# A change to a kernel

A Trainium2 kernel in raw Bass. Each change is traced through the code before it is run; then its result is given, and at the end why.

## The inputs

From the reference program:

~~~python
kernel_name = 'mk_rec_standalone_d1_rec_r8_24cf80'
~~~

The reference program's inputs, by name, type and shape:

~~~text
r_target_item: int32 [256, 2]
r_hist_item: int32 [256, 200, 2]
r_neg_hist_item: int32 [256, 200, 2]
r_hist_valid_lens: int32 [256]
r_sparse_feature: int32 [256, 8]
L0_rec_dense_feature: float32 [256, 16]
L0_rec_emb: float32 [12500, 32]
L0_rec_gru_wih: float32 [192, 64]
L0_rec_gru_whh: float32 [192, 64]
L0_rec_gru_bih: float32 [192]
L0_rec_gru_bhh: float32 [192]
L0_rec_augru_wih: float32 [192, 64]
L0_rec_augru_whh: float32 [192, 64]
L0_rec_augru_bih: float32 [192]
L0_rec_augru_bhh: float32 [192]
L0_rec_att_w1: float32 [256, 64]
L0_rec_att_b1: float32 [64]
L0_rec_att_w2: float32 [64, 16]
L0_rec_att_b2: float32 [16]
L0_rec_att_w3: float32 [16, 1]
L0_rec_att_b3: float32 [1]
L0_rec_bn_gamma: float32 [336]
L0_rec_bn_beta: float32 [336]
L0_rec_dnn_w1: float32 [336, 256]
L0_rec_dnn_b1: float32 [256]
L0_rec_dnn_w2: float32 [256, 128]
L0_rec_dnn_b2: float32 [128]
L0_rec_out_w: float32 [128, 1]
L0_rec_out_b: float32 [1]
~~~

## The kernel

This version passes the check below. Parts that the changes do not touch are left out, as marked.

~~~python
from contextlib import ExitStack
from itertools import count
from dataclasses import dataclass, replace
import concourse.bass as bass
from concourse import mybir
F32 = mybir.dt.float32
BF16 = mybir.dt.bfloat16
I32 = mybir.dt.int32
U32 = mybir.dt.uint32
ALU = mybir.AluOpType
ACT = mybir.ActivationFunctionType
AX = mybir.AxisListType
B, T, E, V = 256, 200, 32, 12500
D = 2 * E
HALF = D
# ... lines 16 to 23 left out
S = B // NG
UN = 8
BODIES = T // UN
# ... lines 27 to 34 left out
GG, AA, AG = 0, 1, 2
@dataclass(frozen=True)
class Phase:
    modes: tuple
    aug: bool
    att: int
    query: int
    att_before: int
    query_before: int
    first: tuple = ()
    second: tuple = ()
    reset: tuple = ()
    soft: int = -1
    turns: tuple = (1, 4)
    name: str = ""
    @property
    def width(self):
        return S * len(self.modes)
    @property
    def plain(self):
        return self.modes == (AA, AA)
    @property
    def parts(self):
        if len(self.modes) == 2 and self.modes[0] == self.modes[1]:
# ... lines 59 to 70 stand in the diff
MIX_3 = Phase((AG, AG), True, 2 * S, 2, 2 * S, 2, first=("x3",), second=("x4",))
SOFT_3 = Phase((AG, AG), True, S, 2, 2 * S, 2, first=("x4",), reset=((1, 1),), soft=2, turns=(2, 4))
MIX_4 = Phase((AG, AA), True, S, 2, S, 2, first=("x4",))
SOFT_4 = Phase((AA, AA), True, 0, 2, S, 2, reset=((1, 0),), soft=3)
REST = Phase((AA, AA), True, 0, 0, 0, 0)
def build_dien(nc, lens_row, lens_col, ints, dense, emb, gate_w, gate_b, att_w1, att_b1, att_w2, att_b2,
               att_w3, att_b3, bn_par, w1, b1, w2, b2, out_w, out_b, out):
    ctx = ExitStack()
    with ctx:
# ... lines 80 to 87 left out
        fetched = sb("fetched", [P, 8, 2, D])
# ... lines 89 to 112 left out
        slot_no = sb("slot_no", [D, T])
# ... lines 114 to 125 left out
        part_col = sb("part_col", [P, 4, E])
# ... lines 127 to 129 left out
        pick = sb("pick", [P, 4, 2 * P], BF16)
# ... lines 131 to 136 left out
        ab3 = sb("ab3", [D, 1])
        target = sb("target", [P, 2, D])
        query = sb("query", [P, 4, S])
        hq = sb("hq", [P, 4, S])
        qh = sb("qh", [P, 2, 4 * S])
        att1 = sb("att1", [P, 4 * S])
        att2 = sb("att2", [P, 4 * S])
# ... lines 144 to 157 left out
        keep_t = sb("keep_t", [P, P])
        state = sb("state", [P, UN, P])
        sparse = sb("sparse", [P, 2, NSP * E])
        dense_sb = sb("dense_sb", [P, 2, ND])
        late = ringf[:, 0:8 * B].rearrange("p (k n) -> p k n", n=B)
        feat = [late[:, 0, :], late[:, 1, :], sb("feat2", [P, B])[:, :]]
# ... lines 164 to 166 left out
        mv = sb("mv", [P, 3, 2])
# ... lines 168 to 204 left out
        s_turned = {k: sem(f"s_turned_{k}") for k in ("x1", "x2", "x3", "x4")}
        s_filed = {k: sem(f"s_filed_{k}") for k in ("x1", "x2", "x3", "x4")}
# ... lines 207 to 214 left out
        s_setup = sem("s_setup")
# ... lines 216 to 262 left out
        v_ok = sem("v_ok")
        def limited(value, low, high):
            return value if isinstance(value, int) else value.with_bounds(min_val=low, max_val=high)
        class Plan:
            def __init__(self, eng):
                eng.wait_ge(s_bounds, 1)
                n = [eng.value_load(ends_i[0:1, g:g + 1], min_val=0, max_val=T) for g in range(NG)]
                n1 = larger(eng, "n1", (n[0] + (UN - 1)) >> 3, 9, 9, BODIES)
                n2, n3, n4 = [larger(eng, f"n{g + 1}", (n[g] + (UN - 1)) >> 3, 1, 1, BODIES) for g in range(1, NG)]
                s2 = larger(eng, "s2a", n1 * 2 - n2 * 2, (n1 + 4) >> 1, 6, 2 * BODIES)
                self.s2 = smaller(eng, "s2", s2, n1 - 3, 6, BODIES - 3)
                self.before = larger(eng, "before", self.s2 - 1, 5, 5, BODIES - 4)
                e2 = larger(eng, "e2", self.s2 + n2, n1 + 3, 12, 2 * BODIES)
                e3 = larger(eng, "e3", n1 - 1 + n3, e2 + 2, 14, 2 * BODIES + 2)
                e4 = larger(eng, "e4", e2 + 1 + n4, e3 + 2, 16, 3 * BODIES + 1)
                self.e = [n1, e2, e3, e4]
                end = larger(eng, "end_a", n1 * 2 + 1, e2 + 1 + n2, 13, 4 * BODIES)
                end = larger(eng, "end_b", end, e3 + 1 + n3, 13, 4 * BODIES)
                self.end = larger(eng, "end", end, e4 + 1 + n4, 13, 4 * BODIES)
        def run(eng, plan, one):
            e = plan.e
            def loop(phase, low, high):
# ... lines 285 to 291 stand in the diff
            one(WIDE_1, eng.snap(e[0] - 1), SOFT_1)
            one(SOFT_1, e[0], MIX_2)
            loop(MIX_2, e[0] + 1, e[1] - 1)
            one(MIX_2_LAST, eng.snap(e[1] - 1))
            one(SOFT_2, e[1])
            loop(MIX_3, e[1] + 1, e[2])
            one(SOFT_3, e[2], MIX_4)
            loop(MIX_4, e[2] + 1, e[3])
            one(SOFT_4, e[3], REST)
            loop(REST, e[3] + 1, plan.end)
        def since(eng, plan, phase, body, g):
            known = {(SOFT_1, 0): 0, (SOFT_2, 1): 0, (SOFT_3, 2): 0, (SOFT_4, 3): 0}.get((phase, g))
            if known is not None:
                return known
            return larger(eng, f"since{g}", body - plan.e[g], 1, 1, 4 * BODIES)
        def has_bias(phase, u):
            return phase.plain and not (phase is SOFT_4 and u < 2)
        def bias(mode, g):
            return bias_col[:, 4 * mode + g:4 * mode + g + 1]
        def slot_of(eng, name, body):
            if isinstance(body, int):
                return body % RING * RB
            return held(eng, name, (body & (RING - 1)) * RB, 0, (RING - 1) * RB)
        def ticks(slot, tick, n, width):
            flat = ringf[:, bass.ds(limited(slot + tick * P, 0, (RING * UN - n) * P), n * P)]
# ... lines 317 to 319 left out
        def scores_of(eng, g, plan):
            k = (0, 1, 2, 1)[g]
            start = [0, plan.s2, plan.e[0] - 1, plan.e[1] + 1][g]
            first = UN if g == 0 else held(eng, "scores_at", start * UN + UN, UN, 52 * UN)
            return k, first
        block = ctx.enter_context(nc.Block())
        @block.sync
        def _(sp):
# ... lines 328 to 331 left out
            sp.dma_start(gw[0:D, 12:18, :], gate_w[0:D, 6:12, :]).then_inc(s_weights, 16)
            sp.dma_start(gw[D:P, 12:18, :], gate_w[D:P, 0:6, :]).then_inc(s_weights, 16)
            sp.dma_start(gb_col[:, 0:12], gate_b).then_inc(s_weights, 16)
            sp.dma_start(gb_col[0:D, 12:18], gate_b[0:D, 6:12]).then_inc(s_weights, 16)
            sp.dma_start(gb_col[D:P, 12:18], gate_b[D:P, 0:6]).then_inc(s_weights, 16)
# ... lines 337 to 357 left out
            starts = [0, plan.s2, sp.snap(plan.e[0] - 1), sp.snap(plan.e[1] + 1)]
            sp.wait_ge(s_nought, 1)
            sp.wait_ge(s_filed["x1"], 2)
# ... lines 361 to 369 left out
            def rows_of(g, nxt):
                return held(sp, f"first{g}", (nxt - plan.e[g] - 1) * UN, 0, ROWS - UN)
            def load_att(g, first, at, landed):
                half, blk = aug_at[g]
                src = att_dram[g, bass.ds(first, UN), :].rearrange("(a t) d -> a t d", a=1)
                sp.dma_start(mult[half * D:(half + 1) * D, bass.ds(at, UN), blk * S:(blk + 1) * S],
                             src.to_broadcast([D, UN, S])).then_inc(landed, 16)
            def interest_slots(groups, body):
                return [slot_of(sp, f"keep{g}", body + plan.e[g] + 1 - starts[g]) for g in groups]
            def keep_interests(groups, slots, low, landed):
                for g, slot in zip(groups, slots):
                    half, blk = gru_at[g]
                    to_half, to_blk = aug_at[g]
# ... lines 383 to 389 stand in the diff
            attended = {MIX_2: 1, MIX_2_LAST: 1, SOFT_2: 2, MIX_3: 2, SOFT_3: 3, MIX_4: 3, SOFT_4: 4, REST: 4}
            e = plan.e
            def one(phase, body, nxt=None):
                base = body * UN if isinstance(body, int) else sp.snap(body * UN)
                at, firsts, loads = None, [], 0
                if phase.aug:
                    loads = attended[phase] - (1 if phase.soft >= 0 else 0)
                    seen = held(sp, "seen", since(sp, plan, phase, body, loads - 1) * (16 * loads), 16, 64 * 100)
                if phase.aug or phase.soft >= 0:
                    at = held(sp, "at", ((body + 1) & 1) * UN, 0, UN)
                    firsts = [rows_of(g, body + 1) for g in range(loads)]
                if phase.soft >= 0:
                    firsts.append(0)
                groups = groups_in.get(phase, ())
                slots = interest_slots(groups, body)
                if loads:
                    k = len(firsts) - 1
                    sp.wait_ge(state_ok, base + 1)
                    sp.wait_ge(s_bc[loads - 1], seen)
                    for g in range(loads):
                        load_att(g, firsts[g], at, s_bc[k])
                if groups:
                    sp.wait_ge(state_ok, base + 5)
                    keep_interests(groups, slots, 0, s_low)
                if phase.soft >= 0:
                    save_att(phase.soft)
                    load_att(phase.soft, 0, at, s_bc[phase.soft])
                if groups:
                    sp.wait_ge(state_ok, base + 9)
                    keep_interests(groups, slots, 4, s_high)
            run(sp, plan, one)
# ... lines 421 to 427 left out
        def _(pool):
# ... lines 429 to 445 left out
            def entry_of(uses, unit):
                return unit * 4 if isinstance(unit, int) else held(pool, "entry", unit * 4, 0, TABLE - 4 * len(uses))
            def stage(uses, g, at):
                f, n = uses[0][0], len(uses)
                for k, use in uses:
# ... lines 451 to 454 left out
            def fetch(f):
                for k in range(2):
                    for i in range(2):
                        gather(fetched[:, f, k, i * E:(i + 1) * E],
# ... lines 459 to 467 left out
            for c in range(2):
                for f in range(2):
                    gather(target[:, c, f * E:(f + 1) * E], misc_idx[:, c, f:f + 1]).then_inc(s_target, 16)
# ... lines 471 to 474 left out
            def sequence(phase, body):
                sets = phase.first + phase.second
                if phase is MIX_2_LAST:
                    sets += ("x4",)
                elif phase is SOFT_2:
                    sets = ("x3",)
                out = []
                for key in sets:
# ... lines 483 to 493 stand in the diff
                    if key == "x3a":
                        out += [(((4, 1),), 2, larger(pool, "none", body - e[0], 0, 0, 1), "x3", 0)]
                    if key == "x3" and phase is WIDE_1:
                        own = larger(pool, "own", body - e[0], 1, 1, 2)
                        out += [(((5, 1),), 2, own, "x3", 0), (((4, 2),), 2, 2, "x3", 1), (((5, 2),), 2, 3, "x3", 2)]
                    elif key == "x3":
                        n = since(pool, plan, phase, body, 0) + 2
                        unit = n * 2
                        if phase is SOFT_1:
                            unit = larger(pool, "third", (body - e[0] + 2) * 2, 4, 4, 6)
                        out += [(((4, n + 1), (5, n + 1)), 2, unit, "x3", n + 1)]
                    if key == "x4":
                        if phase is MIX_2_LAST:
                            n, unit = 0, larger(pool, "none", body - e[1], 0, 0, 1)
                        else:
                            n = since(pool, plan, phase, body, 1)
                            unit = n * 2
                        out += [(((6, n + 1), (7, n + 1)), 3, unit, "x4", n)]
                return out
            entry = (SOFT_3,)
            def one(phase, body, nxt=None):
                seq = sequence(phase, body)
                if not seq:
                    return
                if phase in entry:
# ... lines 519 to 525 stand in the diff
                    if not (isinstance(free, int) and free == 0):
                        pool.wait_ge(s_turned[key], free)
                    f, use = uses[0]
                    pool.wait_ge(s_stage[f], use)
                    next_uses, next_g, unit = (seq[k + 1] if k + 1 < len(seq) else ahead)[:3]
                    entry_at = entry_of(next_uses, unit)
                    same = uses[0][0] == next_uses[0][0]
                    for n in range(len(uses)):
                        if n == len(uses) - 1 and not same:
                            stage(next_uses, next_g, entry_at)
                        fetch(uses[n][0])
                    if same:
                        stage(next_uses, next_g, entry_at)
            run(pool, plan, one)
            for c in range(2):
                for f in range(NSP):
                    gather(sparse[:, c, f * E:(f + 1) * E], misc_idx[:, c, 2 + f:3 + f]).then_inc(s_sparse, 16)
        @block.tensor
        def _(pe):
# ... lines 545 to 562 left out
            def turn(keys, second, phase, body, n0, n1):
                at = 2 * P if second else 0
                for key in keys:
                    use, units = use_of(key, phase, body, n0, n1)
# ... lines 567 to 570 left out
                        at += P
                    last.then_inc(s_turned[key[0:2]], 1)
            def turn_own():
                pe.wait_ge(s_filed["x3"], 2)
                pe.wait_ge(s_pair[5], 64)
                nc.tensor.transpose(turn_bank[:, 0:P], fetched[:, 5, :, :].rearrange("p k d -> p (k d)"),
                                    ident[:, :]).then_inc(s_turned["x3"], 1)
# ... lines 578 to 591 stand in the diff
                    return n0 + 3, ((4, n0 + 3), (5, n0 + 3))
                return n1 + 1, ((6, n1 + 1), (7, n1 + 1))
            def begin_with_bias(to, g, n):
                k = {R_: 0, Z_: 1, N_: 2}[g]
                mm(to[:, 0:n * 2 * P], bias_t[:, :], pick[:, k:k + n, :].rearrange("p k d -> p (k d)"), start=True,
                   stop=True, skip_group_check=True)
            def seed(to, phase, g, x_of):
# ... lines 599 to 616 left out
            def pair_of_states(p, width):
                two = state[:, 2 * p:2 * p + 2, :]
                return two.rearrange("p t c -> p (t c)") if width == P else two[:, :, 0:width]
            def att_layer1(p, width, m):
# ... lines 621 to 623 left out
                mm(bank_1[:, 0:2 * width], aw1[:, 3, :], qh[:, p % 2, 0:2 * width], start=False,
                   stop=True).then_inc(s_l1, 1)
            def att_layer2(p, width, m):
                pe.wait_ge(s_a1, m + 1)
                mm(bank_2[:, 0:2 * width], aw2[:, p, :], att1[:, 0:2 * width], start=p == 0, stop=p == 3,
                   skip_group_check=True).then_inc(s_l2, 1)
            def att_layer3(width, body1):
                pe.wait_ge(s_a2, body1)
                for k in range(2 * width // P):
                    last = mm(bank_2[:, 4 * S + 8 * k:4 * S + 8 * (k + 1)], att2[:, k * P:(k + 1) * P], aw3[:, :],
                              start=k == 0, stop=True, skip_group_check=True)
                last.then_inc(s_l3, 1)
            def att_turn(g):
                pe.wait_ge(s_prob, g + 1)
                nc.tensor.transpose(turn_bank[:, 0:S], prob[:, 0:P], ident[0:S, 0:S])
                nc.tensor.transpose(turn_bank[0:T - P, S:2 * S], prob[:, P:T], ident[0:S, 0:S]).then_inc(s_pt, 1)
            def keep_busy(n):
                for _ in range(n):
                    mm(bank_1[:, 0:P], ident[:, :], ident[:, :], start=True, stop=True)
# ... lines 643 to 656 stand in the diff
            def target_queries():
                pe.wait_ge(s_target, 64)
                pe.wait_ge(s_feat, 1)
                nc.tensor.transpose(bank_1[:, 0:P], target[:, :, :].rearrange("p c d -> p (c d)"),
                                    ident[:, :]).then_inc(s_query, 1)
                pe.wait_ge(s_qcopy, 5)
                mm(bank_2[:, 0:4 * S], aw1[:, 0, :], query[:, :, :].rearrange("p k d -> p (k d)"), start=True,
# ... lines 664 to 672 stand in the diff
                    pe.wait_ge(s_filed["x2"], body * 2 + n0 * 2)
                if phase in (MIX_3, SOFT_3):
                    pe.wait_ge(s_filed["x4"], n1 * 2)
# ... lines 676 to 682 stand in the diff
                nxt = nxt or phase
                base = body * UN if isinstance(body, int) else pe.snap(body * UN)
                sets = phase.first + phase.second
                n0 = n1 = None
                for u in range(UN):
                    q, t1 = u // 2 % 2, base + (u + 1)
                    w = phase.width
                    if u == 5 and phase.soft >= 0:
                        first_filed(phase, body, n0, n1)
                        if phase.soft == 3:
                            pe.wait_ge(s_ptc, 3)
                    pe.wait_ge(keep_ok, t1)
                    add_state(bank_r, 0, phase, u, lambda mode: minus_r[:, mode, :], keep_t)
# ... lines 696 to 699 left out
                    h = state[:, (u + UN - 1) % UN, :]
# ... lines 701 to 705 left out
                    if u == 2 and phase.att_before:
                        att_layer3(phase.att_before, body + 1)
                    if u % 2 == 0:
                        width = phase.att_before if u == 0 else phase.att
                        if u == 2 and phase is ALONE_FIRST:
# ... lines 711 to 716 left out
                        if u == 0:
                            here = 0 if phase is ALONE_FIRST else slot.copy()
                            if "x3" in sets or phase in (MIX_2, MIX_2_LAST):
                                n0 = -1 if phase is WIDE_1 else since(pe, plan, phase, body, 0)
                            if "x4" in sets:
                                n1 = since(pe, plan, phase, body, 1)
                            filed_before(phase, body, n0, n1)
# ... lines 724 to 726 left out
                        if phase is WIDE_1 and u in (2, 4):
                            pe.wait_ge(s_filed["x3"], 2 + u // 2)
                        if u == UN - 2:
                            first_filed(phase, body, n0, n1)
                            if phase is MIX_3:
                                pe.wait_ge(s_filed["x4"], n1 * 2 + 1)
                            if phase is ALONE_LAST:
                                pe.wait_ge(s_filed["x3"], 1)
# ... lines 735 to 737 left out
                    else:
                        width = phase.att_before if u == 1 else phase.att
# ... lines 740 to 742 left out
                        if width and u < UN - 1:
                            if u == 3 and phase.att_before:
# ... lines 745 to 749 left out
                    if u in (3, 4) and phase is SOFT_4:
                        keep_busy(3 * u - 7)
                    if u == 0 and phase is ALONE_FIRST:
                        target_queries()
                    if u == 1 and phase is ALONE_FIRST:
                        pe.wait_ge(s_parts, 1)
                        nc.tensor.transpose(bank_1[:, P:2 * P], part_col[:, :, :].rearrange("p k d -> p (k d)"),
                                            ident[:, :]).then_inc(s_partt, 1)
                    if u == 0 and phase is WIDE_1:
                        turn_own()
                    if u == phase.turns[0] and phase.first:
                        if phase is WIDE_1:
                            pe.wait_ge(s_filed["x3"], 4)
                        if phase in copied:
                            pe.wait_ge(s_ptc, copied[phase])
                        turn(phase.first, False, phase, body, n0, n1)
                    if u == phase.turns[1] and phase.second:
                        first_filed(phase, body, n0, n1)
                        turn(phase.second, True, phase, body, n0, n1)
                    if u == 5 and phase.soft >= 0:
                        att_turn(phase.soft)
            def one_and_sparse(phase, body, nxt=None):
                one(phase, body, nxt)
                if phase is SOFT_4:
# ... lines 774 to 780 left out
            for k, rows_ in enumerate((P, P, D + ND)):
# ... lines 782 to 800 left out
        def _(act):
# ... lines 802 to 816 left out
            A(feat[2][D:D + ND, :], bank_2[0:ND, 0:B], ACT.Copy).then_inc(s_feat, 1)
# ... lines 818 to 824 left out
            s2x2 = act.snap(plan.s2 * 2)
            def file_pair(g, at, slot, q):
                half, blk = gru_at[g]
                src = turn_bank[q * D:(q + 1) * D, at:at + 2 * P].rearrange("p (w e j) -> p w e j", w=2, e=2)
                dst = ringf[half * D:(half + 1) * D, bass.ds(slot, RB)]
                dst = dst.rearrange("p (w q e c) -> p w q e c", w=2, q=2, e=2)[:, :, q, :, blk * S:(blk + 1) * S]
                return A(dst, src, ACT.Copy)
            def file_one(g, at, slot, q):
                half, blk = gru_at[g]
                src = turn_bank[q * D:(q + 1) * D, at:at + P].rearrange("p (e j) -> p e j", e=2)
                dst = ringf[half * D:(half + 1) * D, bass.ds(slot, RB // 2)]
                dst = dst.rearrange("p (q e c) -> p q e c", q=2, e=2)[:, q, :, blk * S:(blk + 1) * S]
                return A(dst, src, ACT.Copy)
            act.wait_ge(s_turned["x1"], 1)
            for q in range(2):
                file_pair(0, 0, 0, q).then_inc(s_filed["x1"], 1)
            def target_copies():
                act.wait_ge(s_query, 1)
                for half, k, c, e_ in ((0, 0, 0, 0), (1, 0, 0, 1), (1, 1, 1, 0), (1, 2, 1, 1), (1, 3, 1, 0)):
                    A(query[half * D:(half + 1) * D, k, :], bank_1[c * D:(c + 1) * D, e_ * S:(e_ + 1) * S],
                      ACT.Copy).then_inc(s_qcopy, 1)
            def unit_slot(name, unit):
                return held(act, name, ((s2x2 + unit) & (2 * RING - 1)) * (RB // 2), 0, (2 * RING - 1) * (RB // 2))
            def file_set(keys, second, q, phase, body, then, n0, n1):
                at = 2 * P if second else 0
                for key in keys:
                    if key == "x1":
# ... lines 852 to 866 stand in the diff
                    if key == "x3a":
                        act.wait_ge(s_turned["x3"], 1)
                        file_one(2, at, then, q).then_inc(s_filed["x3"], 1)
                        at -= P
                    if key == "x3":
                        act.wait_ge(s_turned["x3"], n0 + 4)
                        file_pair(2, at, then, q).then_inc(s_filed["x3"], 1)
                    if key == "x4":
                        act.wait_ge(s_turned["x4"], n1 + 1)
                        file_pair(3, at, then, q).then_inc(s_filed["x4"], 1)
                    at += 2 * P
            def att_relu1(width, m):
                act.wait_ge(s_l1q, m)
                act.wait_ge(s_l2, m)
                A(att1[:, 0:2 * width], bank_1[:, 0:2 * width], ACT.Relu).then_inc(s_a1, 1)
            def att_relu2(width, seen):
                act.wait_ge(s_l2, seen)
                A(att2[:, 0:2 * width], bank_2[:, 0:2 * width], ACT.Relu, bias=ab2[:, :]).then_inc(s_a2, 1)
            def exps(g):
                k, first = scores_of(act, g, plan)
                act.wait_ge(s_max, g + 1)
                A(prob[:, :], score[:, k, bass.ds(first, T)], ACT.Exp, bias=smx[:, :],
# ... lines 889 to 908 left out
            def one(phase, body, nxt=None):
                base = body * UN if isinstance(body, int) else act.snap(body * UN)
                sets = phase.first + phase.second
                then = n0 = n1 = None
                w = phase.width
                if phase is WIDE_1:
                    own = act.snap(slot_of(act, "own", body) + RB // 2)
                for u in range(UN):
                    q, t1 = u // 2 % 2, base + (u + 1)
                    lo = u % 2 * w
                    act.wait_ge(r_mm, t1)
                    by_tanh = phase.soft >= 0 and u in (3, 4)
                    biased = has_bias(phase, u)
                    gate(r_t, phase, bank_r, lo, R_, by_tanh, biased).then_inc(r_ok, 1)
                    act.wait_ge(z_mm, t1)
                    gate(z_t, phase, bank_z[q], lo, Z_, by_tanh, biased).then_inc(z_ok, 1)
                    if u % 2:
                        width = phase.att_before if u == 1 else phase.att
                        if width:
                            att_relu1(width, body * 4 + (u // 2 + 1))
                    act.wait_ge(pre_ok, t1)
                    A(n_t[:, 0:w], bank_n[q][:, lo:lo + w], ACT.Tanh).then_inc(n_ok, 1)
                    if u == 0 and phase is ALONE_FIRST:
                        target_copies()
                    if u == 1 and phase.att_before:
                        att_relu2(phase.att_before, body * 4 + 2)
                    if u == 1:
                        then = slot_of(act, "then", body + 1)
                        if "x3" in sets or phase is MIX_2:
                            n0 = -1 if phase is WIDE_1 else since(act, plan, phase, body, 0)
                        if "x4" in sets:
                            n1 = since(act, plan, phase, body, 1)
                    if u in (0, 1) and phase is WIDE_1:
                        act.wait_ge(s_turned["x3"], 2)
                        file_one(2, 0, own, u).then_inc(s_filed["x3"], 1)
                    if u - phase.turns[0] in (1, 2):
                        file_set(phase.first, False, u - phase.turns[0] - 1, phase, body, then, n0, n1)
                    if u - phase.turns[1] in (1, 2):
                        file_set(phase.second, True, u - phase.turns[1] - 1, phase, body, then, n0, n1)
                    if u == 2 and phase.soft >= 0:
                        A(table_call[:, :], iota_p[:, :], ACT.Exp, scale=0.0)
                    if u == 3 and phase.soft >= 0:
                        exps(phase.soft)
                    if u == 4 and phase.soft >= 0:
                        load_gate_functions()
            run(act, plan, one)
            A(table_call[:, :], iota_p[:, :], ACT.Sqrt)
            act.wait_ge(s_var, 1)
            A(std[:, :], mv[:, :, 1], ACT.Sqrt).then_inc(s_std, 1)
# ... lines 958 to 963 left out
        def _(dve):
            v = nc.vector
            linked = [0]
            def link(ins):
                linked[0] += 1
                ins.then_inc(s_dve, 1)
                dve.wait_ge(s_dve, linked[0])
# ... lines 971 to 973 left out
            link(v.tensor_scalar(lcol_i[:, :], lcol_i[:, :], 0.0, float(T), ALU.max, ALU.min))
            v.scalar_tensor_tensor(key_row, lrow_i, float(B), iota_b, ALU.mult, ALU.add)
            v.tensor_scalar(key_col[:, 0:1], iota_p[:, :], 0.0, None, ALU.add)
            link(v.tensor_scalar(key_col[:, 1:2], iota_p[:, :], float(P), None, ALU.add))
            link(v.scalar_tensor_tensor(key_col[:, :], lcol_i[:, :], float(B), key_col[:, :], ALU.mult, ALU.add))
            for k in range(2):
                link(v.tensor_scalar(above, key_row, key_col[:, k:k + 1], None, ALU.is_gt))
                link(v.reduce_sum(rank[:, k:k + 1], above, AX.X))
            for k in range(2):
                v.tensor_scalar(perm2[:, k, :], pos2, rank[:, k:k + 1], None, ALU.is_equal)
            dve.wait_ge(s_raw, 16)
            link(v.tensor_scalar(rows[:, :, :], raw[:, :, :], -float(V), float(V - 1), ALU.max, ALU.min))
            at = IDX + MISC - 1
            v.tensor_copy(rows[:, 0, at:at + 1], lcol_i[:, 0:1])
            v.tensor_copy(rows[:, 1, at:at + 1], lcol_i[:, 1:2]).then_inc(s_perm, 1)
            for k in range(2):
# ... lines 990 to 999 stand in the diff
                for e in range(2):
                    half = slice(e * S, (e + 1) * S)
                    own = src[half, 0:IDX].rearrange("p (k two f) -> p k two f", two=2, f=2)[:, :, e, :]
                    to = wrap[half, g, :].rearrange("p (k f) -> p k f", f=2)
                    last = v.tensor_scalar(to, own, 0.0, float(V), ALU.is_lt, ALU.mult)
                link(last)
# ... lines 1006 to 1013 left out
                link(v.tensor_scalar(wrap_misc[half, c, :], src[half, IDX:IDX + 2 + NSP], 0.0, float(V), ALU.is_lt,
# ... lines 1015 to 1022 left out
            for k in (Z_, 3 + Z_):
                v.tensor_scalar(gw[:, k, :], gw[:, k, :], -1.0, None, ALU.mult)
                v.tensor_scalar(gw[D:P, 12 + k, :], gw[D:P, 12 + k, :], -1.0, None, ALU.mult)
# ... lines 1026 to 1028 left out
                                gb_col[:, 6 * k + 3:6 * k + 5], ALU.add)
                v.tensor_copy(bias_col[:, 4 * k + 2:4 * k + 3], gb_col[:, 6 * k + 2:6 * k + 3])
                last = v.tensor_copy(bias_col[:, 4 * k + 3:4 * k + 4], gb_col[:, 6 * k + 5:6 * k + 6])
            link(last)
            link(v.tensor_scalar(bias_col[:, Z_:Z_ + 1], bias_col[:, Z_:Z_ + 1], -1.0, None, ALU.mult))
            z = 4 * AG + Z_
            link(v.tensor_scalar(bias_col[D:P, z:z + 1], bias_col[D:P, z:z + 1], -1.0, None, ALU.mult))
# ... lines 1036 to 1049 stand in the diff
                v.memset(v_t[:, k:k + 1], 0.0).then_inc(free, 1)
            v.memset(z_t[:, :], 0.0).then_inc(s_setup, 1)
# ... lines 1052 to 1057 stand in the diff
                    last = v.tensor_copy(part_col[:, :, part], part_b[:, :])
                    if part < 2:
                        link(last)
                        link(v.tensor_tensor(left_b[:, :], left, part_col[:, :, part], ALU.subtract))
                        left = left_b[:, :]
                last.then_inc(s_parts, 1)
            def query_part():
# ... lines 1065 to 1075 left out
            def att_query(k, width, p):
                v.tensor_tensor(pair_view(qh[:, p % 2, 0:2 * width], width), twice(query, k, width),
                                state[:, 2 * p:2 * p + 2, 0:width], ALU.mult).then_inc(s_qh, 1)
# ... lines 1079 to 1082 left out
            def file_scores(width, body):
                dve.wait_ge(s_l3, body + 1)
                at = limited(body * UN, 0, 80 * UN)
# ... lines 1086 to 1096 left out
            def score_max(g):
                k, first = scores_of(dve, g, plan)
                x = score[:, k, bass.ds(first, T)]
                dve.wait_ge(s_sc, e[g] + 1)
                link(v.scalar_tensor_tensor(x, x, ab3[:, :], prob[:, :], ALU.add, ALU.add))
                link(v.reduce_max(smx[:, :], x, AX.X))
                v.tensor_scalar(smx[:, :], smx[:, :], -1.0, None, ALU.mult).then_inc(s_max, 1)
            def masks(g):
                link(v.tensor_scalar(mask[:, :], slot_no[:, :], len_f[:, g:g + 1], None, ALU.is_lt))
                link(v.tensor_scalar(prob[:, :], mask[:, :], 1.0, MASKED, ALU.subtract, ALU.mult))
            def normalise(g):
                dve.wait_ge(s_exp, g + 1)
                link(v.reciprocal(ssum[:, :], ssum[:, :]))
# ... lines 1110 to 1115 left out
            attended = {MIX_2: 1, MIX_2_LAST: 1, SOFT_2: 1, MIX_3: 2, SOFT_3: 2, MIX_4: 3, SOFT_4: 3, REST: 4}
            flip = Kept(dve, "flip", 0, UN * P)
            shares = Kept(dve, "shares", 0, 4 * BODIES * UN)
            landed = Kept(dve, "landed", 16, 64 * 100)
            def one(phase, body, nxt=None):
                base = body * UN if isinstance(body, int) else dve.snap(body * UN)
# ... lines 1122 to 1124 left out
                for u in range(UN):
                    q, t1 = u // 2 % 2, base + (u + 1)
                    lo, hn = u % 2 * w, 4 * S + u % 2 * w
                    before, after = state[:, (u + UN - 1) % UN, 0:w], state[:, u, 0:w]
# ... lines 1129 to 1151 left out
                    if phase.aug:
                        a1 = begun + (u + 1)
                        share = az_t[:, :]
                        v.tensor_tensor(share, z_t[:, :], multf[:, bass.ds(limited(flip_now + u * P, 0, (2 * UN - 1) * P), P)],
                                        ALU.mult).then_inc(az_ok, 1)
                        dve.wait_ge(az_ok, a1)
                    clear = phase.reset if u == UN - 1 else ()
                    last = v.scalar_tensor_tensor(keep_t[:, 0:w], share, -1.0, before, ALU.add, ALU.mult)
                    for half, blk in clear:
                        link(last)
                        last = v.memset(keep_t[half * D:(half + 1) * D, blk * S:(blk + 1) * S], 0.0)
                    last.then_inc(keep_ok, 1)
                    kept = 1 if phase.width == S or phase is WIDE_1 else 17
                    if u == 0 and phase is not REST:
                        dve.wait_ge(s_low, base * 4 + kept)
                    if u == UN // 2 and phase is not REST:
# ... lines 1168 to 1170 left out
                    for half, blk in clear:
                        link(last)
                        last = v.memset(v_t[half * D:(half + 1) * D, blk * S:(blk + 1) * S], 0.0)
# ... lines 1174 to 1176 left out
                    v.tensor_tensor(after, v_t[:, 0:w], keep_t[:, 0:w], ALU.subtract).then_inc(state_ok, 1)
                    if u % 2 == 0:
                        width, k = (phase.att_before, phase.query_before) if u == 0 else (phase.att, phase.query)
                        if width:
                            att_add_query(k, width, body * 4 + (u // 2 + 1))
                    elif phase.att:
                        dve.wait_ge(state_ok, t1 + 1)
                        att_query(phase.query, phase.att, u // 2)
                    if u == 0 and phase is ALONE_FIRST:
                        bias_parts()
                    if u == 1 and phase is ALONE_FIRST:
                        query_part()
                    if u == 0 and phase.soft >= 0:
                        masks(phase.soft)
                    if u == 2 and phase.att_before:
                        file_scores(phase.att_before, body)
                    if u == 2 and phase.soft >= 0:
                        score_max(phase.soft)
                    if u == 4 and phase.soft >= 0:
                        normalise(phase.soft)
                    if u == 5 and phase.soft >= 0:
                        copy_turned(phase.soft)
                    if u == 5 and (phase.aug or phase is SOFT_1):
                        k = attended.get(phase, 0) - (1 if phase.soft < 0 else 0)
                        flip.set(((body + 1) & 1) * (UN * P))
                        shares.set(larger(dve, "gone", body - e[0], 0, 0, 4 * BODIES) * UN)
# ... lines 1203 to 1221 left out
            v.tensor_scalar(mv[:, :, 1], mv[:, :, 1], BN_EPS, None, ALU.add).then_inc(s_var, 1)
# ... lines 1223 to 1236 left out
        self.eng, self.low, self.high = eng, low, high
        self.register = eng.alloc_register(f"{name}_{next(SERIAL)}")
        self.set(low)
        self.value = bass.RuntimeValue.of_register_unchecked(self.register, min_val=low, max_val=high)
# ... lines 1241 to 1247 left out
    return bass.RuntimeValue.of_register_unchecked(out, min_val=low, max_val=high)
def larger(eng, name, a, b, low, high):
    out = eng.alloc_register(f"{name}_{next(SERIAL)}")
    eng.reg_alu(out, eng.to_reg(a), eng.to_reg(b), ALU.max)
    return bass.RuntimeValue.of_register_unchecked(out, min_val=low, max_val=high)
def smaller(eng, name, a, b, low, high):
    out = eng.alloc_register(f"{name}_{next(SERIAL)}")
    eng.reg_alu(out, eng.to_reg(a), eng.to_reg(b), ALU.min)
    return bass.RuntimeValue.of_register_unchecked(out, min_val=low, max_val=high)
# ... lines 1257 to 1321 left out
~~~

## The check

Each version is built for the chip and then run in the instruction-level simulator with its race detector on. The run must end, and the outputs must be finite and agree with the reference within bounds. A version can fail by a data race, a semaphore race, a deadlock, NaN or inf, wrong values, a read of memory that it has not written, or a refusal by the build. The simulator fills memory that was never written with NaN and refuses most reads of bytes that still belong to an earlier tile. The race detector takes semaphore waits and drains, with what follows from them, as order. Queue order serves between TensorE's matmuls and transposes, except in the row-tile case below; on another engine it does not order a compute instruction's write after an earlier compute instruction's read, whatever the distance. It also counts as data races, when nothing orders them, two engines on one PSUM bank and 32-partition quadrant, reads included; two matmuls from different row tiles of one tiling mode into one bank and quadrant; and two Pool instructions in which different Q7 cores both read or both write the same 16 partitions, the cores being counted from each operand's start partition. A wait on an engine's compute instruction covers its earlier compute instructions. Most reads of SBUF or PSUM bytes last written under another tensor's name are refused, padding included.

## Change 1, to the kernel above

~~~diff
--- before.py
+++ after.py
@@ -59,12 +59,13 @@
             return ((self.modes[0], 0, 2 * S),)
         return tuple((m, k * S, S) for k, m in enumerate(self.modes))
 ALONE = Phase((GG,), False, S, 0, S, 0, first=("x1",), second=("x2",))
-ALONE_FIRST = replace(ALONE, att_before=0, second=("x22",))
+ALONE_FIRST = replace(ALONE, att_before=0, second=())
+ALONE_SECOND = replace(ALONE, second=("x22",), name="second")
 ALONE_RESET = replace(ALONE, reset=((1, 0),), second=("x22",))
 ALONE_BOTH = replace(ALONE, name="both")
 ALONE_LAST = replace(ALONE, second=("x3a", "x2"))
 WIDE_1 = Phase((GG, GG), False, 2 * S, 0, S, 0, first=("x3",), second=("x2",), turns=(3, 5))
-SOFT_1 = Phase((GG, GG), False, 2 * S, 0, 2 * S, 0, first=("x3",), reset=((0, 0),), soft=0)
+SOFT_1 = Phase((GG, GG), False, 2 * S, 0, 2 * S, 0, first=("x3", "x2"), reset=((0, 0),), soft=0)
 MIX_2 = Phase((AG, AG), True, 2 * S, 0, 2 * S, 0, first=("x3",), second=("x22",))
 MIX_2_LAST = replace(MIX_2, second=())
 SOFT_2 = Phase((AG, AG), True, 2 * S, 2, 2 * S, 0, first=("x3", "x4"), reset=((0, 1), (1, 0)), soft=1)
@@ -285,7 +286,8 @@
                 with eng.Fori(0, high - low) as i:
                     one(phase, eng.snap(limited(low + i, 0, 4 * BODIES)))
             one(ALONE_FIRST, 0)
-            loop(ALONE, 1, plan.before)
+            one(ALONE_SECOND, 1)
+            loop(ALONE, 2, plan.before)
             one(ALONE_RESET, plan.before)
             loop(ALONE_BOTH, plan.s2, e[0] - 2)
             one(ALONE_LAST, eng.snap(e[0] - 2), WIDE_1)
@@ -383,7 +385,7 @@
                     dst = ringf[to_half * D:(to_half + 1) * D, bass.ds(slot, RB)].rearrange("p (t c) -> p t c", c=P)
                     sp.dma_start(dst[:, low:low + 4, to_blk * S:(to_blk + 1) * S],
                                  state[half * D:(half + 1) * D, low:low + 4, blk * S:(blk + 1) * S]).then_inc(landed, 16)
-            groups_in = {ALONE: (0, 1), ALONE_FIRST: (0, 1), ALONE_RESET: (0, 1), ALONE_BOTH: (0, 1),
+            groups_in = {ALONE: (0, 1), ALONE_FIRST: (0, 1), ALONE_SECOND: (0, 1), ALONE_RESET: (0, 1), ALONE_BOTH: (0, 1),
                          ALONE_LAST: (0, 1), WIDE_1: (0, 1, 2),
                          SOFT_1: (1, 2), MIX_2: (1, 2), MIX_2_LAST: (1, 2),
                          SOFT_2: (2, 3), MIX_3: (2, 3), SOFT_3: (2, 3), MIX_4: (2, 3)}
@@ -483,11 +485,11 @@
                     if key == "x1":
                         out += [(((f, body + 2),), 0, body * 2 + (2 + f), "x1", body + 1) for f in (0, 1)]
                     if key == "x2":
-                        out += [(((2, body + 1),), 1, body + (1 if phase is ALONE else 2), "x2", body)]
-                    if key == "x22" and phase is ALONE_FIRST:
+                        out += [(((2, body),), 1, body + (0 if phase is ALONE else 1), "x2", body - 1)]
+                    if key == "x22" and phase is ALONE_SECOND:
                         out += [(((2, 1), (3, 1)), 1, 0, "x2", 0)]
                     elif key == "x22" and phase is ALONE_RESET:
-                        out += [(((2, body + 1), (3, 2)), 1, body + 1, "x2", body)]
+                        out += [(((2, body), (3, 2)), 1, body, "x2", body - 1)]
                     elif key == "x22":
                         n = since(pool, plan, phase, body, 0)
                         out += [(((2, body), (3, n + 2)), 1, n * 2 + e[0], "x2", body - 1)]
@@ -519,7 +521,7 @@
                     uses, g, unit = seq[0][:3]
                     stage(uses, g, entry_of(uses, unit))
                 after = body + 1
-                follow = {ALONE_FIRST: ALONE, ALONE_RESET: ALONE_BOTH, ALONE_LAST: WIDE_1, WIDE_1: SOFT_1, SOFT_1: MIX_2,
+                follow = {ALONE_FIRST: ALONE_SECOND, ALONE_SECOND: ALONE, ALONE_RESET: ALONE_BOTH, ALONE_LAST: WIDE_1, WIDE_1: SOFT_1, SOFT_1: MIX_2,
                           MIX_2_LAST: SOFT_2, SOFT_2: MIX_3, SOFT_3: MIX_4}.get(phase, phase)
                 ahead = sequence(follow, after)[0]
                 for k, (uses, g, unit, key, free) in enumerate(seq):
@@ -578,14 +580,10 @@
             def use_of(key, phase, body, n0, n1):
                 if key == "x1":
                     return body + 2, ((0, body + 2), (1, body + 2))
+                if key == "x22":
+                    return body, ((2, body), (3, {ALONE_SECOND: 1, ALONE_RESET: 2}.get(phase) or n0 + 2))
                 if key == "x2":
-                    return body + 1, ((2, body + 1),)
-                if key == "x22":
-                    if phase is ALONE_FIRST:
-                        return 1, ((2, 1), (3, 1))
-                    if phase is ALONE_RESET:
-                        return body + 1, ((2, body + 1), (3, 2))
-                    return body, ((2, body), (3, n0 + 2))
+                    return body, ((2, body),)
                 if key == "x3a":
                     return 1, ((4, 1),)
                 if key == "x3":
@@ -643,14 +641,13 @@
             keep_busy(14)
             plan = Plan(pe)
             e = plan.e
-            keep_busy(10)
-            pe.wait_ge(s_setup, 1)
             pe.wait_ge(s_permc, 1)
             for f in (0, 1):
                 pe.wait_ge(s_pair[f], 64)
                 last = nc.tensor.transpose(turn_bank[:, f * P:(f + 1) * P],
                                            fetched[:, f, :, :].rearrange("p k d -> p (k d)"), ident[:, :])
             last.then_inc(s_turned["x1"], 1)
+            pe.wait_ge(s_setup, 1)
             pe.wait_ge(s_filed["x1"], 2)
             for to, g in ((bank_r, R_), (bank_z[0], Z_), (bank_n[0], N_)):
                 seed(to, ALONE, g, lambda width: ticks(0, 0, 2, width))
@@ -664,9 +661,9 @@
                    stop=True).then_inc(s_hq, 1)
             def filed_before(phase, body, n0, n1):
                 if phase in (ALONE, ALONE_RESET):
+                    pe.wait_ge(s_filed["x2"], body * 2)
+                if phase in (ALONE_BOTH, ALONE_LAST, WIDE_1, SOFT_1):
                     pe.wait_ge(s_filed["x2"], body * 2 + 2)
-                if phase in (ALONE_BOTH, ALONE_LAST, WIDE_1, SOFT_1):
-                    pe.wait_ge(s_filed["x2"], body * 2 + 4)
                 if phase is WIDE_1:
                     pe.wait_ge(s_filed["x3"], 2)
                 if phase in (MIX_2, MIX_2_LAST):
@@ -676,7 +673,7 @@
             def first_filed(phase, body, n0, n1):
                 for key in phase.first:
                     uses = use_of(key, phase, body, n0, n1)[0]
-                    pe.wait_ge(s_filed[key], uses * 2 + (2 if key == "x3" else 0))
+                    pe.wait_ge(s_filed[key], uses * 2 + {"x3": 2, "x2": 4}.get(key, 0))
             copied = {MIX_2: 1, MIX_2_LAST: 1, MIX_3: 2, SOFT_3: 2, MIX_4: 3}
             slot = Kept(pe, "slot", 0, (RING - 1) * RB)
             def one(phase, body, nxt=None):
@@ -852,15 +849,15 @@
                         act.wait_ge(s_turned["x1"], body + 2)
                         file_pair(0, at, then, q).then_inc(s_filed["x1"], 1)
                     if key == "x2":
-                        act.wait_ge(s_turned["x2"], body + 1)
-                        unit = body + (1 if phase is ALONE else 2)
+                        act.wait_ge(s_turned["x2"], body)
+                        unit = body + (0 if phase is ALONE else 1)
                         file_one(1, at, unit_slot("unit", unit), q).then_inc(s_filed["x2"], 1)
                     if key == "x22":
-                        if phase is ALONE_FIRST:
+                        if phase is ALONE_SECOND:
                             act.wait_ge(s_zero_late, 256)
-                        act.wait_ge(s_turned["x2"], {ALONE_FIRST: 1, ALONE_RESET: body + 1}.get(phase, body))
+                        act.wait_ge(s_turned["x2"], body)
                         for k in range(2):
-                            unit = k if phase is ALONE_FIRST else body + (1 + k)
+                            unit = k if phase is ALONE_SECOND else body + k
                             if phase in (MIX_2, MIX_2_LAST):
                                 unit = n0 * 2 + e[0] + k
                             file_one(1, at + k * P, unit_slot(f"unit{k}", unit), q).then_inc(s_filed["x2"], 1)
@@ -990,10 +987,13 @@
                 last = v.tensor_scalar(perm[:, k, :], iota_b, rank[:, k:k + 1], None, ALU.is_equal)
             last.then_inc(s_plain, 1)
             v.memset(table[:, :, IDX // 2:], 0)
-            v.memset(pick[:, :, :], 0.0)
-            link(v.memset(part_col[:, :, :], 0.0))
-            for k in range(4):
-                v.memset(pick[k * E:k * E + 3, k, :], 1.0)
+            v.memset(state[:, :, :], 0.0)
+            v.memset(qh[:, :, :], 0.0)
+            v.memset(att1[:, :], 0.0)
+            v.memset(att2[:, :], 0.0)
+            v.memset(query[:, :, :], 0.0)
+            v.memset(keep_t[:, :], 0.0)
+            v.memset(mv[:, :, :], 0.0)
             for g in range(NG):
                 dve.wait_ge(s_sorted, g + 1)
                 src = sort_bank[g]
@@ -1036,14 +1036,6 @@
             v.tensor_scalar(half_col[:, :], bias_col[:, :], 0.5, None, ALU.mult)
             v.tensor_tensor(aw1[:, 1, :], aw1[:, 1, :], aw1[:, 2, :], ALU.subtract)
             v.tensor_tensor(aw1[:, 0, :], aw1[:, 0, :], aw1[:, 2, :], ALU.add)
-            v.memset(qh[:, :, :], 0.0)
-            v.memset(att1[:, :], 0.0)
-            v.memset(att2[:, :], 0.0)
-            v.memset(query[:, :, :], 0.0)
-            v.memset(feat[2][0:D, :], 0.0)
-            v.memset(mv[:, :, :], 0.0)
-            v.memset(state[:, :, :], 0.0)
-            v.memset(keep_t[:, :], 0.0)
             link(v.memset(v_t[:, :], 0.0))
             for k, free in enumerate((state_ok, v_ok, keep_ok, s_qh, s_low, s_high, s_l1, s_l1q, s_a1, s_a1, s_l2, s_l2,
                                       s_a2, s_l3, s_sc)):
@@ -1052,6 +1044,10 @@
             plan = Plan(dve)
             e = plan.e
             def bias_parts():
+                v.memset(pick[:, :, :], 0.0)
+                link(v.memset(part_col[:, :, :], 0.0))
+                for k in range(4):
+                    v.memset(pick[k * E:k * E + 3, k, :], 1.0)
                 left = bias_col[:, 4 * AA:4 * AA + 4]
                 for part in range(3):
                     link(v.tensor_copy(part_b[:, :], left))
~~~

### Trace

1. Diff in order.
 - Phases: `ALONE_FIRST` loses its second set. New `ALONE_SECOND` takes "x22". `SOFT_1.first` gains "x2".
 - Run order: body 1 becomes `ALONE_SECOND`, and the `ALONE` loop starts at 2.
 - SP: `groups_in` gains the new phase.
 - Pool: x2/x22 uses, units and `free` drop by one, and `follow` gains an entry.
 - PE: `use_of` is renumbered. `keep_busy(10)` (bank_1) goes. The `s_setup` wait moves behind the two transposes into `turn_bank`. The thresholds in `filed_before` and `first_filed` change.
 - ACT: x2/x22 turn waits and units shift, and the `s_zero_late` wait moves from body 0 to body 1.
 - DVE: `state`, `qh`, `att1`, `att2`, `query`, `keep_t` and `mv` are cleared earlier. The `feat[2][0:D]` clear is gone. The `pick`/`part_col` setup moves into `bias_parts`.

2. Units of group 1 filed. SECOND (body 1) files units 0 and 1. `ALONE` body b files unit b (2, 3, ...). RESET at `before` files `body + k`, that is before and before+1. BOTH at s2 = before+1 files body+1 = before+2. That identity needs s2 >= 6, which the `smaller`/`larger` pair gives. LAST (e0-2) files e0-1, WIDE_1 files e0, SOFT_1 files e0+1. MIX_2 at e0+1 has n = 1 and files `n0 * 2 + e[0]` = e0+2 and e0+3. No gap and no repeat.

3. Are units ready when read? Body b of group 1 needs units 2(b-s2) and the next one. With n1 = 9, s2 = 6: body 6 needs 0,1; body 9 (SOFT_1) needs 6,7; body 10 needs 8,9. Filed by the end of body 9: up to 10. The seed at u = 6 of body 9 needs unit 8, filed by body 7. For large n1, s2 >= (n1+4)>>1, so MIX_2's first body needs at most about n1, and n1+1 is filed. Closed.

4. `s_turned["x2"]`: one per turn, so it reaches b after body b. ACT waits `body`. Pool's `free` is body-1 before overwriting `fetched[:, 2]`. SECOND has free 0, which the integer test skips. SOFT_1 turns use e0. MIX_2 at e0+1 waits e0+1, as it did. Buffer 3: use 1 in SECOND, 2 in RESET, n0+2 = 3 in the first MIX_2. `.get(phase) or n0 + 2` does not evaluate `n0` for the first two. Counts agree.

5. `s_filed["x2"]`: SECOND adds 4 (two copies for each q) and `ALONE` adds 2. Start of body 2: 4, wait 2*2 = 4. Start of ALONE body b: 2b. RESET starts at 2b and adds 4. BOTH then starts at 2(b-1)+4 = 2b+2, its wait. LAST, WIDE_1 and SOFT_1 follow that law. After SOFT_1: 2e0+4. MIX_2 waits 2(e0+1)+2 = 2e0+4. All exact, so no early pass and no hang.

6. SOFT_1 in detail. PE turns x3 into columns 0..2P and x2 into 2P..3P at u = 1. ACT files at u = 2 and 3, taking x3 at 0 and then x2 after `at += 2 * P`. `first_filed` at u = 5 waits x2 to `body * 2 + 4` = 2e0+4, posted by ACT at u = 3. `att_turn` writes `turn_bank` only after it. The previous reader, WIDE_1's filing at u = 6 and 7, is covered by the u = 0 wait 2e0+2. No bank conflict and no cycle.

7. Body 0 to body 1. `ALONE_FIRST` no longer calls `first_filed` at u = 4, but u == UN-2 still calls it, so x1 filing is done before body 1's turn. SECOND has no `filed_before`; there is no earlier second set to protect against. Body 2's wait on 4 covers SECOND's reads of `turn_bank`.

8. Pool lookahead. FIRST ends on f = 1 and looks at x1 f = 0 of body 1. SECOND goes x1, x1, (2,3), then ALONE's x1. SOFT_1 goes (4,5), then 2, then MIX_2's 4. Stage counts for f = 2 run 1, 2, ..., e0, e0+1. `(2,1),(3,1)` are consecutive entries from unit 0. Legal and in step.

9. `pick` moved. `bias_parts` clears it, links, writes the ones, and later links cover those before `s_parts`. PE waits `s_parts` before transposing `part_col`, and `begin_with_bias` serves plain phases much later. Start partitions are 0, 32, 64, 96. Closed.

10. Earlier clears. `link(v.memset(v_t...))` still follows all of them and precedes the `state_ok`, `keep_ok`, `s_qh`, `s_a1` credits, so PE and ACT see them. Could one overlay setup scratch such as `iota_b` or `perm2`, whose backing lines are left out? No printed line ties either to `state`, so no fault can be stated.

11. The moved `s_setup` wait. The transposes read `fetched` after `s_pair`, and `ident`, which `keep_busy` already used. `turn_bank` would clash only if DVE still read it as a sort bank; the definition is left out, and `s_permc` is still waited. Seeds using `gw` remain behind `s_setup`, and so do all matmuls on cleared buffers. Removing `keep_busy(10)` drops no wait.

12. `s_zero_late`. Formerly ACT's body 0 filing waited 256, and PE's body 1 wait on `s_filed["x2"]` inherited it. Now PE's first wait on `s_filed["x2"]` behind it is at body 2. Does body 1 read a late-cleared slot? It reads slot 1 and, at u = 6, the start of slot 2. The old body 0 already read the start of slot 1 at u = 6 with no such wait, so some slots are cleared early; whether slot 2 is among them stands in lines left out. ACT's own writes to group 1 slots (s2 >= 6) still follow the wait. An open risk, not a shown fault.

13. `feat[2][0:D]` loses its clear. The closing layers take D + ND rows of it, and rows D upward are written by ACT. Rows 0..D-1 are written in omitted lines if at all. The closing layers give P+P+D rows besides the dense ones, which fits real features filling them. The `mv` clear, needed for partly written columns, is retained.

14. Weighing: every printed count closes. The riskiest new access is the x2 transpose and filing in SOFT_1 beside `att_turn`, closed by `{"x3": 2, "x2": 4}` in `first_filed`. What remains is the unseen extent of the late clear, scratch overlays, and the dropped feature clear. The forecast is a pass, with a data race as the likeliest failure.

Verdict before the run: it passes the check (chance of passing: 66 in 100).

### Result

The version was refused by the build.

~~~text
negative_wait: it waits on a semaphore against a negative constant, or a register that may be negative, for which a chip waits for ever: leave such a wait out: ['Pool_tmp_2161', 'Pool_tmp_2163']
loaded_wait: it waits on a semaphore against a value that is loaded from memory and that nothing bounds; a chip waits for ever on a negative one: load it with value_load(min_val=, max_val=), which asserts them, or wait against max(value, 0): ['Pool_tmp_2161', 'Pool_tmp_2163']
~~~

## Trying a fix

The build refuses two Pool waits whose limits, `Pool_tmp_2161` and `Pool_tmp_2163`, come from loaded values and are not proved non-negative. The message does not name their source lines. On Pool the change lowers the group 1 counts: `x2` goes from use `body + 1` and free `body` to `body` and `body - 1`, and the `ALONE_RESET` branch does the same. `free` goes straight into `pool.wait_ge(s_turned[key], free)`; the left-out part of `stage` likely also waits on a count derived from `use`. At run time `body` is at least 2 in these branches, so the counts are right, but the build needs a visible lower bound. One `larger` result with floor 1 gives it for both `free` and `use`, in the form that `x4` already has, and changes no count. Dropping the wait would expose `fetched[:, 2]`.

~~~diff
--- before.py
+++ after.py
@@ -486,9 +486,11 @@
                         out += [(((f, body + 2),), 0, body * 2 + (2 + f), "x1", body + 1) for f in (0, 1)]
                     if key == "x2":
-                        out += [(((2, body),), 1, body + (0 if phase is ALONE else 1), "x2", body - 1)]
+                        was = larger(pool, "was", body - 1, 1, 1, 4 * BODIES)
+                        out += [(((2, was + 1),), 1, body + (0 if phase is ALONE else 1), "x2", was)]
                     if key == "x22" and phase is ALONE_SECOND:
                         out += [(((2, 1), (3, 1)), 1, 0, "x2", 0)]
                     elif key == "x22" and phase is ALONE_RESET:
-                        out += [(((2, body), (3, 2)), 1, body, "x2", body - 1)]
+                        was = larger(pool, "was", body - 1, 1, 1, 4 * BODIES)
+                        out += [(((2, was + 1), (3, 2)), 1, body, "x2", was)]
                     elif key == "x22":
                         n = since(pool, plan, phase, body, 0)
~~~

The maximum is an explicit floor, so `was` and `was + 1` are provably positive, and with `body` at least 2 they equal `body - 1` and `body`. All counts stay as traced. The added registers, also made while looking ahead, are a small risk. The build stopped before simulation, so a late-cleared ring slot or the dropped `feat[2][0:D]` clear may still show a second fault. A pass is somewhat more likely than not. Chance of passing: 64 in 100.

The patched version passed the check.

The run confirms that a floor on the x2 counts in the two rewritten entries satisfies the build; it was not run on a chip. It does not separate `free` from `use`; the reading of `stage` was a guess at left-out lines. Run-time counts are unchanged, so the patch only quiets the check. It gives up no part of the change. `MIX_2` keeps `body - 1` and passed unmended.

## Why change 1 failed

The rule comes from the message: the build must be able to show that a wait value is non-negative; a true value that happens to be positive is not enough. Before the change these x2 entries waited on `body` itself, so no subtraction stood between the body's own floor and the wait. Which phases the two ids belong to was not isolated.

On a chip. The build refuses this version, so no program exists and nothing reaches a chip.

The trace in hindsight. Step 4's counts hold, but it left out the question that decided the result. It noted "Pool's `free` is body-1" and checked the count, and excused only `ALONE_SECOND`, where "free 0, which the integer test skips". It did not ask whether the build could prove the same value non-negative. The printed `limited(low + i, 0, 4 * BODIES)` beside `pool.wait_ge(s_turned[key], free)` showed a declared floor of only 0, which does not by itself cover the subtraction. Step 5's counts hold but concern PE only.

`MIX_2` already waited on `body - 1` in the passing kernel, and still does in the patched version. Its `low` is `e[0] + 1`, and `e[0]` is a max with 9; whether that is what the check accepts was not tested. It goes through the same `limited` call, so that floor alone does not decide a refusal; how the check derives its bounds is not printed.

Step 12's open risk, the late clear, and step 13's dropped feature clear are untouched by the patch. The patched version passed, so neither showed as a fault in that run. Step 14's forecast of a pass was wrong. It rested on the counts closing, named a data race as the likeliest failure and never weighed a refusal.

To carry over. When a change subtracts from a loop body or plan register that feeds `wait_ge`, recompute the declared lower bound as well as the true value: a floor of 0 in `limited` does not by itself cover `body - 1`.
